# A change to a kernel

A Trainium2 kernel in raw Bass. Each change is traced through the code before it is run; then its result is given, and at the end why.

## The inputs

From the reference program:

~~~python
kernel_name = 'mk_gnn_ffn_d2_gnn_r8_8d4dd6'
~~~

The reference program's inputs, by name, type and shape:

~~~text
x: float32 [6250, 256]
src: int32 [206250]
dst: int32 [206250]
edge_attr_3: float32 [206250, 3]
L0_gnn_W: float32 [256, 256]
L0_gnn_a_src: float32 [8, 32]
L0_gnn_a_dst: float32 [8, 32]
L0_gnn_edge_W: float32 [256, 3]
L0_gnn_edge_b: float32 [256]
L0_gnn_bias: float32 [256]
L0_ffn_Wr: float32 [256, 8]
L0_ffn_br: float32 [8]
L0_ffn_ln_g: float32 [8, 256]
L0_ffn_ln_b: float32 [8, 256]
L0_ffn_W1: float32 [8, 256, 1024]
L0_ffn_b1: float32 [8, 1024]
L0_ffn_W2: float32 [8, 1024, 256]
L0_ffn_b2: float32 [8, 256]
L1_gnn_W: float32 [256, 256]
L1_gnn_attn_l: float32 [1, 8, 32]
L1_gnn_attn_r: float32 [1, 8, 32]
L1_gnn_bias: float32 [256]
L1_ffn_gate_w: float32 [256, 8]
L1_ffn_gate_b: float32 [8]
L1_ffn_w1: float32 [8, 256, 1024]
L1_ffn_b1: float32 [8, 1024]
L1_ffn_w2: float32 [8, 1024, 256]
L1_ffn_b2: float32 [8, 256]
~~~

## The kernel

This version passes the check below. Parts that the changes do not touch are left out, as marked.

~~~python
from contextlib import ExitStack
import numpy as np
import concourse.bass as bass
from concourse import mybir
F32 = mybir.dt.float32
BF16 = mybir.dt.bfloat16
I32 = mybir.dt.int32
I16 = mybir.dt.int16
ALU = mybir.AluOpType
ACT = mybir.ActivationFunctionType
AX_X = mybir.AxisListType.X
P = 128
N, D, E = 6250, 256, 206250
HEADS, DH = 8, 32
NT = -(-N // P)
NP = NT * P
ROW = D + HEADS
PROJ = D + 2 * HEADS
G = 512
CH = G // P
NG = -(-E // G)
GT = -(-NG // P)
E_FULL = (NG - 1) * G
E_LAST = E - E_FULL
W = GT * P
WIN = 32
# ... lines 27 to 33 stand in the diff
MAXSTEP = -(-(MAXSLOT - 3 * SB) // (2 * SB))
RING = 5
REC = 3 * G + 1
PARTS = 12
# ... lines 38 to 42 left out
assert MAXSLOT <= (2 * MAXSTEP + 3) * SB and (2 * MAXSTEP + 4) * SB <= TL and PARTS * 8 == K3
def semaphores(nc, ctx, prefix):
# ... lines 45 to 48 left out
    def sem(name):
        taken.append(nc.alloc_semaphore(prefix + name))
        return taken[-1]
    ctx.callback(retire)
    return sem
def hold(eng, sem, value, passed):
    eng.wait_ge(sem, value)
    eng.sem_inc(passed, 1)
def plan_phase(nc, io, dr):
    with ExitStack() as ctx:
        sb = lambda n, s, d: ctx.enter_context(nc.sbuf_tensor("pl_" + n, s, d))
        ps = lambda n, s: ctx.enter_context(nc.psum_tensor("pl_" + n, s, F32))
        sem = semaphores(nc, ctx, "pl_")
        FULL = GT - 1
        LEFT = NG - FULL * P
        dst_i = sb("dst_i", [P, GT, G], I32)
        d16 = sb("d16", [P, GT, G], I16)
        attr = sb("attr", [P, GT, G, 3], F32)
        part = sb("part", [P, GT, PARTS, G], BF16)
        ends_i = sb("ends_i", [1, 2, W], I32)
# ... lines 69 to 75 stand in the diff
        grow = sb("grow", [1, 8, W], F32)
        junk = sb("junk", [P, W], F32)
        gq = sb("gq", [P, 2, ST], F32)
        gqi = sb("gqi", [P, ST], I32)
        valid = sb("valid", [P, ST], F32)
        val = sb("val", [P, 4, ST], F32)
        kk = sb("kk", [P, ST], F32)
        blkf = sb("blkf", [P, ST, 2], F32)
        blki = sb("blki", [P, ST, 2], I32)
        flg = sb("flg", [P, ST, 2], F32)
        nbf = sb("nbf", [1, 4], F32)
        nbi = sb("nbi", [1, 4], I32)
        ds = sb("ds", [P, ST, 2 * G], I32)
        es = sb("es", [P, ST, P, 2 * CH], I32)
        df = sb("df", [P, ST, G], F32)
        ne = sb("ne", [P, G - 1], F32)
        rec = sb("rec", [P, ST, REC], BF16)
        ps_b = ps("ps_b", [P, 5, 512])
        s_in, s_end, s_attr, s_pad, s_const, s_z, s_dsp = (sem(n) for n in ("in", "end", "attr", "pad", "const", "z", "dsp"))
# ... lines 95 to 101 stand in the diff
            nc.gpsimd.memset(one[:, :], 1.0).then_inc(s_const, 1)
            nc.gpsimd.iota(giota[:, :], pattern=[[1, W]], base=0, channel_multiplier=0,
                           allow_small_or_imprecise_dtypes=True).then_inc(s_const, 1)
            nc.gpsimd.iota(sid[:, :], pattern=[[P, ST]], base=0, channel_multiplier=1,
# ... lines 106 to 112 stand in the diff
            pool.wait_ge(s_gq, 1)
            pool.wait_ge(s_dsp, 16 * 6)
            for c in range(ST):
                pool.indirect_dma_start(ds[:, c, :], None, dr["dsp"].rearrange("g w e -> g (w e)"),
                                        bass.IndirectOffsetOnAxis(gqi[:, c:c + 1], 0)).then_inc(s_ds[c], 16)
            for t in range(GT):
# ... lines 119 to 122 left out
        def _(sp):
            sp.wait_ge(s_pad, 1)
            v = io["dst"]
            with nc.allow_non_contiguous_dma(reason="the first and the last word of every group, once"):
                sp.dma_start(ends_i[0:1, 0, 0:NG], v[0:E:G].rearrange("(a r) -> a r", a=1)).then_inc(s_end, 16)
                sp.dma_start(ends_i[0:1, 1, 0:NG - 1], v[G - 1:E_FULL:G].rearrange("(a r) -> a r", a=1)).then_inc(s_end, 16)
                sp.dma_start(ends_i[0:1, 1, NG - 1:NG], v[E - 1:E].rearrange("(a r) -> a r", a=1)).then_inc(s_end, 16)
            for n, name in ((1, "dst"), (0, "src")):
                v = io[name]
                sp.dma_start(dr["dsp"][0:NG - 1, n, :], v[0:E_FULL].rearrange("(g e) -> g e", e=G)).then_inc(s_dsp, 16)
                sp.dma_start(dr["dsp"][NG - 1:NG, n, 0:E_LAST], v[E_FULL:E].rearrange("(g e) -> g e", g=1)).then_inc(s_dsp, 16)
                sp.dma_start(dr["dsp"][NG - 1:NG, n, E_LAST:G], pad_i[0:1, n, E_LAST:G]).then_inc(s_dsp, 16)
            sp.wait_ge(s_dsp, 16 * 6)
            sp.dma_start(dst_i[:, 0:FULL, :], dr["dsp"][0:FULL * P, 1, :].rearrange("(t p) e -> p t e", p=P)).then_inc(s_in, 16)
            sp.dma_start(dst_i[0:LEFT, FULL, :], dr["dsp"][FULL * P:NG, 1, :]).then_inc(s_in, 16)
            sp.wait_ge(s_d16, 1)
            for t in range(GT):
                n = P if t < FULL else LEFT
                sp.dma_start(dr["grp"][t * P:t * P + n, :, 1, :],
                             d16[0:n, t, :].unsqueeze(1).to_broadcast([n, PARTS, G])).then_inc(s_st, 16)
            for c in range(ST):
                sp.wait_ge(s_es, c + 1)
# ... lines 145 to 152 stand in the diff
            for c in range(ST):
                sp.wait_ge(s_rec, c + 1)
                sp.dma_start(dr["rec"][c * P:(c + 1) * P, :], rec[:, c, :]).then_inc(s_st, 16)
            sp.wait_ge(s_st, 16 * N_STORES)
        @block.scalar
        def _(act):
            act.wait_ge(s_pad, 2)
            v = io["edge_attr_3"]
            for t in range(FULL):
# ... lines 162 to 176 stand in the diff
                nc.scalar.copy(part[:, t, 0:3, :], attr[:, t, :, :].rearrange("p e c -> p c e")).then_inc(s_hi, 1)
            act.wait_ge(s_ones, 2)
            for t in range(GT):
                act.wait_ge(s_res, t + 1)
                nc.scalar.copy(part[:, t, 4:7, :], attr[:, t, :, :].rearrange("p e c -> p c e")).then_inc(s_mid, 1)
            for t in range(GT):
                n = P if t < FULL else LEFT
                act.wait_ge(s_lo, t + 1)
                act.dma_start(dr["grp"][t * P:t * P + n, :, 0, :], part[0:n, t, :, :].bitcast(I16)).then_inc(s_st, 16)
# ... lines 186 to 193 left out
        def _(v):
            steps = [0]
            def done(ins):
                steps[0] += 1
                ins.then_inc(s_chain, 1)
                v.wait_ge(s_chain, steps[0])
# ... lines 200 to 226 left out
            v.sem_inc(s_row, 1)
# ... lines 228 to 233 left out
            v.sem_inc(s_gq, 1)
# ... lines 235 to 272 left out
def node_phase(nc, io, dr, layer):
    first = layer == 0
    with ExitStack() as ctx:
        sb = lambda n, s, d: ctx.enter_context(nc.sbuf_tensor(f"n{layer}_" + n, s, d))
        ps = lambda n, s: ctx.enter_context(nc.psum_tensor(f"n{layer}_" + n, s, F32))
        sem = semaphores(nc, ctx, f"n{layer}_")
        U = 7
# ... lines 280 to 297 left out
        hp = sb("hp", [P, U, 3, D], BF16)
# ... lines 299 to 301 left out
        a2p = sb("a2p", [P, NT, 3, HEADS], BF16)
# ... lines 303 to 309 left out
        s_st = [sem(f"st{k}") for k in range(U)]
# ... lines 311 to 429 left out
        def _(v):
            steps = [0]
            def done(ins):
                steps[0] += 1
                ins.then_inc(s_chain, 1)
                v.wait_ge(s_chain, steps[0])
# ... lines 436 to 443 left out
            v.sem_inc(s_amat, 1)
# ... lines 445 to 455 left out
            v.sem_inc(s_var, 1)
# ... lines 457 to 463 left out
            def parts(t):
# ... lines 465 to 469 left out
                nc.vector.tensor_tensor(hr[:, k, :], row[:, k, 0:D], hp[:, k, 0, :], ALU.subtract).then_inc(s_r1, 1)
                v.wait_ge(s_r1, t + 1)
                nc.vector.tensor_copy(hp[:, k, 1, :], hr[:, k, :]).then_inc(s_p1, 1)
            def logits(t):
# ... lines 474 to 484 left out
            if not first:
                v.wait_ge(s_a2, NT)
                nc.vector.tensor_copy(a2p[:, :, 0, :], a2f[:, :, :]).then_inc(s_a2s, 1)
                v.wait_ge(s_a2s, 1)
                done(nc.vector.tensor_tensor(a2r[:, :, :], a2f[:, :, :], a2p[:, :, 0, :], ALU.subtract))
                nc.vector.tensor_copy(a2p[:, :, 1, :], a2r[:, :, :]).then_inc(s_a2s, 1)
                v.wait_ge(s_a2s, 2)
                nc.vector.tensor_tensor(a2p[:, :, 2, :], a2r[:, :, :], a2p[:, :, 1, :], ALU.subtract).then_inc(s_a2s, 1)
def edge_phase(nc, io, dr, layer):
    first = layer == 0
    with ExitStack() as ctx:
        sb = lambda n, s, d: ctx.enter_context(nc.sbuf_tensor(f"e{layer}_" + n, s, d))
        ps = lambda n, s: ctx.enter_context(nc.psum_tensor(f"e{layer}_" + n, s, F32))
        sem = semaphores(nc, ctx, f"e{layer}_")
        OHW = SB * CH * WIN
# ... lines 500 to 510 stand in the diff
        eidx = sb("eidx", [P, 2, SB, 2 * CH], I32)
        ns = sb("ns", [P, 2, SB + 1], F32)
        nid = sb("nid", [K3, 2, SB], F32)
        dn = sb("dn", [P, SB, CH], F32)
# ... lines 515 to 521 stand in the diff
        link = sb("link", [1, 2, HEADS * LINKS + 1], F32)
        y = sb("y", [COLS, G], F32)
        bmax = sb("bmax", [COLS, G], F32)
        mx = sb("mx", [COLS, G], F32)
        z = sb("z", [COLS, G], F32)
        wT = sb("wT", [COLS, G], F32)
# ... lines 528 to 532 left out
        mcol = sb("mcol", [1, 2, COLS], F32)
        alog = sb("alog", [P, CH, COLS], F32)
        cf = sb("cf", [COLS, 2], F32)
        res = sb("res", [P, KEEP + 1, ROW], F32)
        cs = sb("cs", [P, ROW], F32)
        if first:
            hp = sb("hp", [K3, RING, D], BF16)
            w_st = sb("w_st", [4, D], F32)
            w_rest = sb("w_rest", [4, D], F32)
            w_part = sb("w_part", [4, 3, D], BF16)
            w_enc = sb("w_enc", [K3, D], BF16)
            adst = sb("adst", [P, 2], F32)
            hmask = sb("hmask", [P, 2, HEADS], F32)
            hwide = sb("hwide", [P, 2, WIDE], F32)
            encr = sb("encr", [P, 2, G], F32)
            u = sb("u", [P, 2, 2, G], F32)
            lk, fmax, near = sb("lk", [COLS, G], F32), sb("fmax", [COLS, G], F32), mx
            nodes, lags = miota, pm
# ... lines 551 to 557 stand in the diff
        ps_X = ps("ps_X", [P, 512])
        ps_o = ps("ps_o", [P, 512])
# ... lines 560 to 566 stand in the diff
            sem(n) for n in ("X", "y", "lk", "f", "b", "turn", "q", "f8", "mr", "mc", "al", "d", "col", "phi", "phb", "cf", "m"))
        s_z, s_exp, s_wt, s_wc, s_sc, s_cs, s_o, s_ev, s_out = (sem(n) for n in ("z", "exp", "wt", "wc", "sc", "cs", "o", "ev", "out"))
        s_pv, s_pp, s_pa, s_ps, s_pg = (sem(n) for n in ("pv", "pp", "pa", "ps", "pg"))
# ... lines 570 to 588 stand in the diff
        block = ctx.enter_context(nc.Block())
        @block.sync
        def _(sp):
            sp.dma_start(nbi[0:1, :], dr["nblk"][:, :]).then_inc(s_nb, 16)
            sp.dma_start(tab[0:1, :], dr["blk"].rearrange("(a r) c -> a (r c)", a=1)).then_inc(s_nb, 16)
            if first:
                with nc.allow_non_contiguous_dma(reason="a 256 x 3 matrix and attention columns transposed, once"):
# ... lines 596 to 606 stand in the diff
                sp.dma_start(ns[:, k, :], dr["nsf"][bass.ds(t, SB + 1)].partition_broadcast(P)).then_inc(s_ns[k], 16)
            def flags(t, k):
                sp.dma_start(fr[:, k, :], dr["rec"][bass.ds(t, SB), :].unsqueeze(1).to_broadcast([SB, HEADS, REC])).then_inc(s_fr[k], 16)
# ... lines 610 to 674 stand in the diff
        def _(pool):
            nc.gpsimd.memset(ident[:, :], 0.0).then_inc(s_const, 1)
            nc.gpsimd.memset(one[:, :], 1.0).then_inc(s_const, 1)
# ... lines 678 to 680 left out
            nc.gpsimd.iota(miota[:, :], pattern=[[1, WIN]], base=0, channel_multiplier=0,
                           allow_small_or_imprecise_dtypes=True).then_inc(s_const, 1)
            nc.gpsimd.iota(pm[:, :], pattern=[[-1, WIN]], base=0, channel_multiplier=1,
# ... lines 684 to 694 left out
            def gather(k, s):
                for j in range(CH):
                    pool.indirect_dma_start(rows[:, k, s, j, :], None, dr["table"][:, :],
                                            bass.IndirectOffsetOnAxis(eidx[:, k, s, j:j + 1], 0)).then_inc(s_rows[k], 16)
# ... lines 699 to 702 left out
            steps = steps_of(pool)
            def phase(b, k, turn):
                hold(pool, s_ei[k], turn * 16 + 16, s_pg)
                for s in range(SB):
                    hold(pool, s_o, b * SB + (O0 + s + 1), s_pg)
                    gather(k, s)
# ... lines 709 to 713 left out
        def _(pe):
            pe.wait_ge(s_const, 9 if first else 6)
            pe.wait_ge(s_ready, 1)
            if first:
                pe.wait_ge(s_we, 16 * 9)
            pe.sem_inc(s_o, O0)
            def enc(b, s, h):
# ... lines 721 to 730 left out
                nc.tensor.matmul(ps_hd[:, h, :], hp[:, ring(s), h * P:(h + 1) * P], ohT[:, par(s), :],
                                 start=True, stop=True).then_inc(s_hd, 1)
# ... lines 733 to 735 left out
            def score(b, s, h, last):
                if last:
                    hold(pe, s_u, (b * SB + s) * 2 + (h + 1), s_pp)
                nc.tensor.matmul(ps_X[0:COLS, :], hwide[:, h, COLS - HEADS * (s + 1):2 * COLS - HEADS * (s + 1)], u[:, par(s), h, :],
                                 start=(s == 0 and h == 0), stop=False, skip_group_check=True).then_inc(s_xa, 1)
            def score_owner(b, s):
                hold(pe, s_oht, b * SB + (s + 1), s_pp)
                nc.tensor.matmul(ps_X[0:COLS, :], aw[:, ring(s), COLS - HEADS * (s + 1):2 * COLS - HEADS * (s + 1)], ohT[:, par(s), :],
                                 start=(s == 0), stop=False, skip_group_check=True).then_inc(s_xa, 1)
# ... lines 745 to 762 left out
            def logits(b):
# ... lines 764 to 794 left out
            def phase(b, k, pre, turn):
                m, n = b + 1, b + 2
                for s in range(SB):
                    total(b, k, s)
                    if pre and s == 2:
                        free_scores(n)
                    if first and pre:
                        for h in range(2):
                            enc(n, s, h)
                            if s >= 2:
                                score(n, s - 2, h, False)
                    if turn and s == 1:
                        logits(m)
                    if not first and pre and s >= 2:
                        score_owner(n, s - 2)
                    if turn and s == 4:
                        turned(m)
                    if turn and s == 7:
                        columns(m)
                    if turn and s == 10:
                        weights(m, 1 - k)
                if pre:
                    for s in range(SB - 2, SB):
                        if first:
                            score(n, s, 0, True)
                            score(n, s, 1, True)
                        else:
                            score_owner(n, s)
# ... lines 823 to 830 left out
            steps = steps_of(pe)
# ... lines 832 to 840 left out
        def _(act):
            act.wait_ge(s_ready, 1)
            act.sem_inc(s_ev, EV0)
# ... lines 844 to 848 left out
            def sources(b, k, turn):
                hold(act, s_rows[k], turn * N_ROWS + N_ROWS, s_pa)
                nc.scalar.copy(alog[:, :, :].rearrange("p j (s h) -> p s j h", h=HEADS), rows[:, k, :, :, D:ROW]).then_inc(s_al, 1)
            def leak(b):
                hold(act, s_X, b + 1, s_pa)
                nc.scalar.activation(y[:, :], ps_X[0:COLS, :], ACT.Copy, scale=0.2).then_inc(s_y, 1)
            def fade(b):
                hold(act, s_d, b + 1, s_pa)
                nc.scalar.activation(phi[0:1, :], dphi[0:1, :], ACT.Exp).then_inc(s_phi, 1)
            def power(b):
                hold(act, s_z, b + 1, s_pa)
                nc.scalar.activation(wT[:, :], z[:, :], ACT.Exp).then_inc(s_exp, 1)
            def place(b, k):
                hold(act, s_wt, b + 1, s_pa)
                nc.scalar.copy(rows[:, k, :, :, D:ROW], ps_w[:, k, :, 0:COLS].rearrange("p j (s h) -> p s j h", h=HEADS)).then_inc(s_wc, 1)
# ... lines 864 to 876 stand in the diff
                        sources(m, 1 - k, turns)
                        leak(m)
                    if turn and s == 6:
                        fade(m)
                    if turn and s == 9:
                        power(m)
# ... lines 883 to 890 stand in the diff
            power(0)
            place(0, 0)
# ... lines 893 to 905 stand in the diff
            def done(ins):
                steps[0] += 1
                ins.then_inc(s_init, 1)
                v.wait_ge(s_init, steps[0])
# ... lines 910 to 912 left out
            nc.vector.memset(res[:, :, :], 0.0)
# ... lines 914 to 921 left out
            if first:
# ... lines 923 to 925 left out
                v.sem_inc(s_ready, 1)
                v.wait_ge(s_w, 48)
                done(nc.vector.tensor_copy(w_part[:, 0, :], w_st[:, :]))
                done(nc.vector.tensor_tensor(w_rest[:, :], w_st[:, :], w_part[:, 0, :], ALU.subtract))
                done(nc.vector.tensor_copy(w_part[:, 1, :], w_rest[:, :]))
                done(nc.vector.tensor_tensor(w_rest[:, :], w_rest[:, :], w_part[:, 1, :], ALU.subtract))
                nc.vector.tensor_copy(w_part[:, 2, :], w_rest[:, :]).then_inc(s_wp, 1)
            else:
                done(nc.vector.memset(aw[:, :, :], 0.0))
                done(nc.vector.tensor_copy(nodes, miota[:, :]))
                done(nc.vector.tensor_copy(lags, pm[:, :]))
                v.sem_inc(s_ready, 1)
            def node_ids(b, k, turn):
                hold(v, s_ns[k], turn * 16 + 16, s_pv)
                nc.vector.tensor_scalar(nid[:, k, :], ns[0:K3, k, 1:SB + 1], q3[0:K3, 0:1], None, ALU.add).then_inc(s_nid, 1)
                hold(v, s_nid, b + 1, s_pv)
            def owners(b, k, s, p):
                t = b * SB + s
# ... lines 944 to 950 stand in the diff
                    hold(v, s_relu, t * 2 + (h + 1), s_pv)
                    hold(v, s_hd, t * 2 + (h + 1), s_pv)
                    if not isinstance(t, int) or t >= 2:
                        hold(v, s_xa, t * 2 + (h - 3), s_pv)
                    nc.vector.scalar_tensor_tensor(u[:, p, h, :], encr[:, h, :], adst[:, h:h + 1], ps_hd[:, h, :],
                                                   ALU.add, ALU.mult).then_inc(s_u, 1)
            def distances(b, k, turn):
                hold(v, s_ei[k], turn * 16 + 16, s_pv)
                hold(v, s_ns[k], turn * 16 + 16, s_pv)
                nc.vector.tensor_tensor(dn[:, :, :], eidx[:, k, :, CH:2 * CH], ns[:, k, 1:SB + 1].unsqueeze(2).to_broadcast([P, SB, CH]),
                                        ALU.subtract).then_inc(s_dn, 1)
                nc.vector.tensor_tensor(dd[:, :], ns[:, k, 1:SB + 1], ns[:, k, 0:SB], ALU.subtract).then_inc(s_dn, 1)
            def one_hots(b, k):
                hold(v, s_dn, b * 2 + 2, s_pv)
                nc.vector.tensor_tensor(oh[:, k, 0:OHW].rearrange("p (x m) -> p x m", m=WIN),
# ... lines 966 to 970 left out
            def largest(b):
                hold(v, s_y, b + 1, s_pv)
                nc.vector.tensor_tensor(lk[:, :], ps_X[0:COLS, :], y[:, :], ALU.max).then_inc(s_lk, 1)
# ... lines 974 to 980 left out
            def chain(b, k):
                nc.vector.tensor_copy(row_of(qrow)[:, :, 0], row_of(mrow)[:, :, LINKS - 2]).then_inc(s_q, 1)
                hold(v, s_turn, b + 1, s_pv)
                nc.vector.tensor_copy(row_of(qrow)[:, :, 1:LINKS - 1].rearrange("a h (s n) -> a n s h", n=2),
                                      ps_s[0:1, 0:2 * COLS].rearrange("a (n s h) -> a n s h", n=2, h=HEADS)).then_inc(s_q, 1)
# ... lines 986 to 994 left out
            def peaks(b, k):
                hold(v, s_col, b + 1, s_pv)
                nc.vector.tensor_copy(cf[:, :], ps_s[0:COLS, CF:CF + 2]).then_inc(s_cf, 1)
# ... lines 998 to 1000 left out
                nc.vector.scalar_tensor_tensor(mx[:, :], fr[:, k, 2 * G + 1:REC], cf[:, 1:2], near[:, :], ALU.add, ALU.max).then_inc(s_m, 1)
                hold(v, s_m, b * 2 + 2, s_pv)
                nc.vector.tensor_tensor(z[:, :], lk[:, :], mx[:, :], ALU.subtract).then_inc(s_z, 1)
            def carried(b):
                hold(v, s_ev, b * SB + EV0, s_pv)
                last = kept(SB - 1)
                nc.vector.tensor_tensor(cs[0:WIN, 0:D].rearrange("p (h c) -> p h c", h=HEADS), res[0:WIN, last, 0:D].rearrange("p (h c) -> p h c", h=HEADS),
                                        ps_s[0:WIN, PH:PH + HEADS].unsqueeze(2).to_broadcast([WIN, HEADS, DH]), ALU.mult).then_inc(s_cs, 1)
                nc.vector.tensor_tensor(cs[0:WIN, D:ROW], res[0:WIN, last, D:ROW], ps_s[0:WIN, PH:PH + HEADS], ALU.mult).then_inc(s_cs, 1)
            def scaled(b, k, s):
# ... lines 1011 to 1013 left out
                nc.vector.tensor_tensor(part, part, ps_w[:, k, :, s * HEADS:(s + 1) * HEADS].unsqueeze(3).to_broadcast([P, CH, HEADS, DH]), ALU.mult).then_inc(s_sc, 1)
            ahead = 1 if first else 0
            def phase(b, k, pre, turn, turns, next_turns):
                m, n = b + 1, b + 2
                if pre:
                    node_ids(n, k, next_turns)
                if first and pre:
                    owners(n, k, 0, par(0))
                carried(b)
                for s in range(SB):
                    if s + 2 < SB:
                        scaled(b, k, s + 2)
                    elif turn:
                        scaled(m, 1 - k, s + 2 - SB)
                    if pre and s + ahead < SB:
                        owners(n, k, s + ahead, par(s + ahead))
                    if first and pre:
                        products(n, s, par(s))
                    if turn and s == 0:
                        distances(m, 1 - k, turns)
                    if turn and s == 1:
                        largest(m)
                    if turn and s == 2:
                        runs_forth(m, 1 - k, turns)
                    if turn and s == 3:
                        runs_back(m, 1 - k)
                    if turn and s == 5:
                        chain(m, 1 - k)
                    if turn and s == 8:
                        peaks(m, 1 - k)
                    if turn and s == 9:
                        one_hots(m, 1 - k)
# ... lines 1046 to 1068 left out
            steps = steps_of(v)
# ... lines 1070 to 1084 left out
R = 7
XW = D + 2
# ... lines 1087 to 1089 left out
def ffn_phases(nc, io, dr, layer, src, rows_in, out):
    first = layer == 0
# ... lines 1092 to 1099 left out
    with ExitStack() as outer:
# ... lines 1101 to 1103 left out
        with ExitStack() as ctx:
            sb = lambda n, s, d: ctx.enter_context(nc.sbuf_tensor(f"r{layer}_" + n, s, d))
            ps = lambda n, s: ctx.enter_context(nc.psum_tensor(f"r{layer}_" + n, s, F32))
            sem = semaphores(nc, ctx, f"r{layer}_")
# ... lines 1108 to 1123 left out
            zero = sb("zero", [P, 8 * XW], F32)
# ... lines 1125 to 1146 left out
            s_xg, s_t, s_xT, s_l, s_lg, s_pick, s_cnt, s_slot, s_sc, s_pp, s_pa, s_pv, s_soft, s_exp, s_in = (
                sem(n) for n in ("xg", "t", "xT", "l", "lg", "pick", "cnt", "slot", "sc", "pp", "pa", "pv", "soft", "exp", "in"))
            s_kept, s_w1 = sem("kept"), sem("w1")
# ... lines 1150 to 1216 left out
            def _(pe):
# ... lines 1218 to 1225 left out
                def logits(i, k):
# ... lines 1227 to 1256 left out
            def _(v):
                steps = [0]
# ... lines 1259 to 1401 left out
        with ExitStack() as ctx:
            sb = lambda n, s, d: ctx.enter_context(nc.sbuf_tensor(f"x{layer}_" + n, s, d))
            ps = lambda n, s: ctx.enter_context(nc.psum_tensor(f"x{layer}_" + n, s, F32))
            sem = semaphores(nc, ctx, f"x{layer}_")
# ... lines 1406 to 1426 left out
            s_const, s_t, s_xT, s_h, s_act, s_y, s_yc, s_pp, s_pa, s_pv, s_ps = (
# ... lines 1428 to 1438 left out
            def _(sp):
                def load(b, k):
                    e = sp.value_load(tab_i[0:1, bass.ds(b, 1)], min_val=0, max_val=EXP - 1)
                    one = lambda name: io[name][bass.ds(e, 1)]
                    sp.dma_start(xin[:, k, :, :], xb[bass.ds(b * TB, TB), :].rearrange("(s p) d -> p s d", p=P)).then_inc(s_ldx[k], 16)
                    if first:
                        sp.dma_start(lng[:, k, :], one("L0_ffn_ln_g").rearrange("a (p c) -> (a p) c", c=DC)).then_inc(s_ldx[k], 16)
                        sp.dma_start(lnb[:, k, :], one("L0_ffn_ln_b").rearrange("a (p c) -> (a p) c", c=DC)).then_inc(s_ldx[k], 16)
                    sp.dma_start(w1[:, k, :, :], one(names["w1"]).rearrange("a (p c) f -> (a p) c f", c=DC)).then_inc(s_ldw[k], 16)
                    sp.dma_start(w2[:, k, :, :], one(names["w2"]).rearrange("a (p j) d -> (a p) j d", j=FC)).then_inc(s_ldw[k], 16)
                    sp.dma_start(b1[:, k, :], one(names["b1"]).rearrange("a (p j) -> (a p) j", j=FC)).then_inc(s_ldw[k], 16)
                    sp.dma_start(b2[:, k, :], one(names["b2"]).rearrange("a d -> (a d)").partition_broadcast(P)).then_inc(s_ldw[k], 16)
# ... lines 1451 to 1520 left out
            def _(act):
                act.sem_inc(s_act, 4)
# ... lines 1523 to 1530 left out
            def _(v):
# ... lines 1532 to 1539 left out
                def rows_of(k, noted):
                    nc.vector.scalar_tensor_tensor(idf[:, 0, :], xin[:, k, :, D], 0.0, spare[:, :], ALU.is_equal, ALU.mult).then_inc(s_ix, 1)
# ... lines 1542 to 1549 left out
                v.sem_inc(s_yc, 1)
# ... lines 1551 to 1555 left out
                with v.Fori(0, pairs) as i:
                    for k in range(2):
# ... lines 1558 to 1570 left out
                        else:
# ... lines 1572 to 1579 left out
                            for n in range(3):
                                hold(v, s_fl, i * 8 + (4 * k + n + 4), s_pv)
                                nc.vector.copy_predicated(part, flag[:, n, :, :],
                                                          bound[:, n, :].unsqueeze(1).to_broadcast([P, SUB, D])).then_inc(s_fl, 1)
                            hold(v, s_fl, i * 8 + (4 * k + 7), s_pv)
                            hold(v, s_gx[k], i * n_sc + n_sc, s_pv)
                            nc.vector.tensor_tensor(part, part, xr[:, k, :, :], ALU.add).then_inc(s_add, 1)
                        hold(v, s_free, i * 2 + (k + 2), s_pv)
                        rows_of(1 - k, i * 8 + (4 * k + 4))
# ... lines 1589 to 1595 stand in the diff
                            ("xb", [(max_blocks(2) + 4) * TB + 2 * P, XW], F32)):
        dr[name] = nc.dram_tensor("sc_" + name, shape, dt).ap()
    return dr
def build(nc, io, out):
    dr = scratch(nc)
# ... lines 1601 to 1611 left out
def kernel(**inputs):
# ... lines 1613 to 1615 left out
    arrays, io = {}, {}
    for name in _INS:
        a = np.ascontiguousarray(inputs[name])
        arrays[f"in_{name}_dram"] = a
        io[name] = nc.dram_tensor(f"in_{name}_dram", a.shape, mybir.dt.from_np(a.dtype), kind="ExternalInput").ap()
# ... lines 1621 to 1624 left out
~~~

## The check

Each version is built for the chip and then run in the instruction-level simulator with its race detector on. The run must end, and the outputs must be finite and agree with the reference within bounds. A version can fail by a data race, a semaphore race, a deadlock, NaN or inf, wrong values, a read of memory that it has not written, or a refusal by the build. The simulator fills memory that was never written with NaN and refuses most reads of bytes that still belong to an earlier tile.

## Change 1, to the kernel above

~~~diff
--- before.py
+++ after.py
@@ -27,7 +27,6 @@
 K3 = 3 * WIN
 SB = 13
 COLS = SB * HEADS
-BEHIND = 31
 MAXSLOT = NG + (N - 1) // WIN
 ST = 5
 TL = ST * P
@@ -69,7 +68,6 @@
         pad_i = sb("pad_i", [1, 2, G], I32)
         zero = sb("zero", [P, 7 * ROW], F32)
         zbf = sb("zbf", [WIN, 3 * D], BF16)
-        npad = sb("npad", [1, BEHIND], I32)
         one = sb("one", [1, P], F32)
         giota = sb("giota", [P, W], F32)
         sid = sb("sid", [P, ST], F32)
@@ -95,7 +93,7 @@
         s_d16, s_rec, s_ones, s_hi, s_res, s_mid, s_lo = (sem(n) for n in ("d16", "rec", "ones", "hi", "res", "mid", "lo"))
         s_row, s_bc, s_chain, s_gq, s_es, s_df, s_tabs, s_st = (sem(n) for n in ("row", "bc", "chain", "gq", "es", "df", "tabs", "st"))
         s_ds = [sem(f"ds{c}") for c in range(ST)]
-        N_STORES = 8 + 2 + 2 + GT + GT + 2 * ST + 6
+        N_STORES = 8 + 2 + GT + GT + 2 * ST + 5
         block = ctx.enter_context(nc.Block())
         @block.gpsimd
         def _(pool):
@@ -106,7 +104,6 @@
                            allow_small_or_imprecise_dtypes=True).then_inc(s_const, 1)
             nc.gpsimd.memset(zero[:, :], 0.0).then_inc(s_z, 1)
             nc.gpsimd.memset(zbf[:, :], 0.0).then_inc(s_z, 1)
-            nc.gpsimd.memset(npad[:, :], NP).then_inc(s_z, 1)
             nc.gpsimd.memset(part[:, :, 3:PARTS:4, :], 0.0).then_inc(s_ones, 1)
             pool.wait_ge(s_ones, 1)
             nc.gpsimd.memset(part[:, :, 3, :], 1.0).then_inc(s_ones, 1)
@@ -145,8 +142,7 @@
                 sp.dma_start(dr["eslot"][c * P:(c + 1) * P, :, :], es[:, c, :, :]).then_inc(s_st, 16)
             sp.wait_ge(s_tabs, 1)
             with nc.allow_non_contiguous_dma(reason="a few hundred slots, once"):
-                sp.dma_start(dr["blk"][0:TL, 0:2].rearrange("(t p) c -> p t c", p=P), blki[:, :, :]).then_inc(s_st, 16)
-                sp.dma_start(dr["blk"][BEHIND:BEHIND + TL, 2:3].rearrange("(t p) c -> p t c", p=P), blki[:, :, 1:2]).then_inc(s_st, 16)
+                sp.dma_start(dr["blk"].rearrange("(t p) c -> p t c", p=P), blki[:, :, :]).then_inc(s_st, 16)
                 sp.dma_start(dr["flg"].rearrange("(t p) c -> p t c", p=P), flg[:, :, :]).then_inc(s_st, 16)
                 sp.dma_start(dr["nsf"][1:1 + TL].rearrange("(t p c) -> p t c", p=P, c=1), blkf[:, :, 1:2]).then_inc(s_st, 16)
             sp.dma_start(dr["nblk"][:, :], nbi[0:1, :]).then_inc(s_st, 16)
@@ -162,15 +158,12 @@
                 act.dma_start(attr[:, t, :, :], v[t * P * G:(t + 1) * P * G, :].rearrange("(p e) c -> p e c", p=P)).then_inc(s_attr, 16)
             act.dma_start(attr[0:LEFT - 1, FULL, :, :], v[FULL * P * G:E_FULL, :].rearrange("(p e) c -> p e c", e=G)).then_inc(s_attr, 16)
             act.dma_start(attr[LEFT - 1:LEFT, FULL, 0:E_LAST, :], v[E_FULL:E, :].rearrange("(p e) c -> p e c", p=1)).then_inc(s_attr, 16)
-            act.wait_ge(s_z, 3)
+            act.wait_ge(s_z, 2)
             for j in range(7):
                 act.dma_start(dr["agg"][j * 7 * P:(j + 1) * 7 * P, :].rearrange("(p j) d -> p (j d)", p=P), zero[:, :]).then_inc(s_st, 16)
             act.dma_start(dr["agg"][NP:NP + WIN, :], zero[0:WIN, 0:ROW]).then_inc(s_st, 16)
             act.dma_start(dr["hp"][NP:NP + WIN, :, :].rearrange("n c d -> n (c d)"), zbf[:, :]).then_inc(s_st, 16)
             act.dma_start(dr["a2p"][NP:NP + WIN, :, :].rearrange("n c d -> n (c d)"), zbf[:, 0:3 * HEADS]).then_inc(s_st, 16)
-            with nc.allow_non_contiguous_dma(reason="a few words, once"):
-                act.dma_start(dr["blk"][0:BEHIND, 2:3].rearrange("r c -> c r"), npad[0:1, :]).then_inc(s_st, 16)
-                act.dma_start(dr["blk"][TL:TL + BEHIND, 0:2], zero[0:BEHIND, 0:2].bitcast(I32)).then_inc(s_st, 16)
             act.dma_start(dr["nsf"][0:1].rearrange("(a b) -> a b", a=1), zero[0:1, 0:1]).then_inc(s_st, 16)
             act.wait_ge(s_attr, 16 * (FULL + 2))
             for t in range(GT):
@@ -500,11 +493,12 @@
         SELW = SB * WIN
         WIDE = 2 * COLS - HEADS
         KEEP = 6
+        PLACES = RING if first else SB
         PAD_M = P - WIN
         ident = sb("ident", [P, P], F32)
         one = sb("one", [1, P], F32)
         nbi = sb("nbi", [1, 4], I32)
-        tab = sb("tab", [1, (TL + BEHIND) * 3], I32)
+        tab = sb("tab", [1, TL * 2], I32)
         q3 = sb("q3", [P, 1], F32)
         miota = sb("miota", [P, WIN], F32)
         pm = sb("pm", [P, WIN], F32)
@@ -515,7 +509,7 @@
         dd = sb("dd", [P, SB], F32)
         oh = sb("oh", [P, 2, OHW + PAD_M], F32)
         sel = sb("sel", [P, 2, SELW + PAD_M], F32)
-        at = sb("at", [K3, RING, 2, G], I16)
+        at = sb("at", [K3, PLACES, 2 if first else 1, G], I16)
         ohT = sb("ohT", [K3, 2, G], BF16)
         rows = sb("rows", [P, 2, SB, CH, ROW], F32)
         fr = sb("fr", [COLS, 2, REC], BF16)
@@ -551,7 +545,7 @@
             ps_enc = ps("ps_enc", [P, 512])
             ps_hd = ps("ps_hd", [P, 2, 512])
         else:
-            aw = sb("aw", [K3, RING, WIDE], BF16)
+            aw = sb("aw", [K3, PLACES, WIDE], BF16)
             ps_k, ps_f, ps_i = ps("ps_k", [P, 512]), ps("ps_f", [P, 512]), ps("ps_i", [P, 512])
             lk, fmax, near = ps_k[0:COLS, :], ps_f[0:COLS, :], ps_f[0:COLS, :]
             nodes, lags = ps_i[:, 0:WIN], ps_i[:, WIN:2 * WIN]
@@ -560,7 +554,7 @@
         ps_w = ps("ps_w", [P, 2, CH, P])
         ps_s = ps("ps_s", [P, 512])
         s_nb, s_const, s_w, s_wp, s_we, s_init, s_ready = (sem(n) for n in ("nb", "const", "w", "wp", "we", "init", "ready"))
-        s_ld = [sem(f"ld{r}") for r in range(RING)]
+        s_ld = [sem(f"ld{r}") for r in range(PLACES)]
         s_ei, s_ns, s_fr, s_rows = ([sem(f"{n}{k}") for k in range(2)] for n in ("ei", "ns", "fr", "rows"))
         s_nid, s_dn, s_oht, s_enc, s_hd, s_relu, s_u, s_xa = (sem(n) for n in ("nid", "dn", "oht", "enc", "hd", "relu", "u", "xa"))
         s_X, s_y, s_lk, s_f, s_b, s_turn, s_q, s_f8, s_mr, s_mc, s_al, s_d, s_col, s_phi, s_phb, s_cf, s_m = (
@@ -570,19 +564,46 @@
         N_LD = 32
         N_ROWS = 16 * SB * CH
         EV0, O0, OUT0 = 10, SB, 16
+        LAG, LEAD = 2, 4
         CF, PH = 2 * COLS, 2 * COLS + 2
         PER = 2 if first else 1
         row_of = lambda tile: tile[0:1, :].rearrange("a (h x) -> a h x", h=HEADS)
         def ring(s):
-            return s % 4 if s < 12 else 4
+            return s if not first else s % 4 if s < 12 else 4
         def loads_of(b, s):
-            return b * (3 * N_LD) + (s // 4 + 1) * N_LD if s < 12 else b * N_LD + N_LD
+            return b * (3 * N_LD) + (s // 4 + 1) * N_LD if first and s < 12 else b * N_LD + N_LD
         def kept(s):
             return s % KEEP if s < 2 * KEEP else KEEP
         def since(s):
             return SB - KEEP if s < KEEP else KEEP if s < 2 * KEEP else SB
         def behind(s):
-            return 5 if s < 4 else 4 if s < 12 else SB
+            return SB if not first else 5 if s < 4 else 4 if s < 12 else SB
+        why = "the planning stage writes only groups and starts of windows that lie inside their arrays"
+        def group_and_node(eng, t):
+            _, vals = nc.values_load_multi_w_load_instructions(tab[0:1, bass.ds(t * 2, 2)], engines=[eng.engine], min_val=0, max_val=NP,
+                                                               skip_runtime_bounds_check_because=why)
+            return (nc.s_assert_within(vals[0], 0, NG - 1, skip_runtime_bounds_check_because=why),
+                    nc.s_assert_within(vals[1], 0, NP, skip_runtime_bounds_check_because=why))
+        def first_node(eng, t):
+            _, vals = nc.values_load_multi_w_load_instructions(tab[0:1, bass.ds(t * 2 + 1, 1)], engines=[eng.engine], min_val=0, max_val=NP,
+                                                               skip_runtime_bounds_check_because=why)
+            return nc.s_assert_within(vals[0], 0, NP, skip_runtime_bounds_check_because=why)
+        def load(eng, r, g, n):
+            if first:
+                eng.dma_start(at[:, r, :, :].rearrange("q c e -> q (c e)"),
+                              dr["grp"][bass.ds(g, 1), :, :, :].rearrange("a m c e -> a m (c e)").to_broadcast([K3 // PARTS, PARTS, 2 * G])
+                              ).then_inc(s_ld[r], 16)
+                eng.dma_start(hp[:, r, :], dr["hp"][bass.ds(n, WIN), :, :].rearrange("n p d -> (n p) d")).then_inc(s_ld[r], 16)
+            else:
+                eng.dma_start(at[:, r, 0, :], dr["grp"][bass.ds(g, 1), 0, 1, :].to_broadcast([K3, G])).then_inc(s_ld[r], 16)
+                with nc.allow_non_contiguous_dma(reason="eight logits of a node's three parts"):
+                    eng.dma_start(aw[:, r, COLS - HEADS:COLS], dr["a2p"][bass.ds(n, WIN), :, :].rearrange("n p d -> (n p) d")).then_inc(s_ld[r], 16)
+        def store(eng, t, s, passed):
+            if not isinstance(t, int) or t > 0:
+                hold(eng, s_out, t * 16 + OUT0, passed)
+            hold(eng, s_ev, t + (1 + EV0), passed)
+            n = first_node(eng, t)
+            eng.dma_start(dr["agg"][bass.ds(n, WIN), :], res[0:WIN, kept(s), :]).then_inc(s_out, 16)
         def steps_of(eng):
             eng.wait_ge(s_nb, 32)
             return eng.value_load(nbi[0:1, 0:1], min_val=1, max_val=MAXSTEP)
@@ -596,11 +617,6 @@
                     sp.dma_start(w_st[0:3, :], io["L0_gnn_edge_W"].rearrange("o c -> c o")).then_inc(s_w, 16)
                     sp.dma_start(adst[:, :], io["L0_gnn_a_dst"].rearrange("(k g) d -> (g d) k", k=2)).then_inc(s_w, 16)
                 sp.dma_start(w_st[3:4, :], io["L0_gnn_edge_b"].rearrange("(a o) -> a o", a=1)).then_inc(s_w, 16)
-            def entry(t):
-                why = "the planning stage writes only groups and starts of windows that lie inside their arrays"
-                _, vals = nc.values_load_multi_w_load_instructions(tab[0:1, bass.ds(t * 3, 3)], engines=[sp.engine], min_val=0, max_val=NP,
-                                                                   skip_runtime_bounds_check_because=why)
-                return [nc.s_assert_within(x, 0, NG - 1 if c == 0 else NP, skip_runtime_bounds_check_because=why) for c, x in enumerate(vals)]
             def tables(t, k):
                 with nc.allow_non_contiguous_dma(reason="an edge's numbers go to the partition that its row goes to"):
                     sp.dma_start(eidx[:, k, :, :], dr["eslot"][bass.ds(t, SB), :, :].rearrange("t p c -> p t c")).then_inc(s_ei[k], 16)
@@ -610,65 +626,58 @@
                 sp.dma_start(link[0:1, k, 0:HEADS * LINKS].rearrange("a (h x) -> a h x", h=HEADS)[:, :, 1:LINKS - 1],
                              dr["flg"][bass.ds(t, SB), :].rearrange("(a t) c -> a (t c)", a=1).unsqueeze(1).to_broadcast([1, HEADS, 2 * SB])
                              ).then_inc(s_fr[k], 16)
-            def load(r, g, n):
-                if first:
-                    sp.dma_start(at[:, r, :, :].rearrange("q c e -> q (c e)"),
-                                 dr["grp"][bass.ds(g, 1), :, :, :].rearrange("a m c e -> a m (c e)").to_broadcast([K3 // PARTS, PARTS, 2 * G])
-                                 ).then_inc(s_ld[r], 16)
-                    sp.dma_start(hp[:, r, :], dr["hp"][bass.ds(n, WIN), :, :].rearrange("n p d -> (n p) d")).then_inc(s_ld[r], 16)
-                else:
-                    sp.dma_start(at[:, r, 1, :], dr["grp"][bass.ds(g, 1), 0, 1, :].to_broadcast([K3, G])).then_inc(s_ld[r], 16)
-                    with nc.allow_non_contiguous_dma(reason="eight logits of a node's three parts"):
-                        sp.dma_start(aw[:, r, COLS - HEADS:COLS], dr["a2p"][bass.ds(n, WIN), :, :].rearrange("n p d -> (n p) d")).then_inc(s_ld[r], 16)
-            def store(t, s, n):
-                hold(sp, s_out, t * 16 - (32 * SB - OUT0), s_ps)
-                hold(sp, s_ev, t - (BEHIND - 1 - EV0), s_ps)
-                sp.dma_start(dr["agg"][bass.ds(n, WIN), :], res[0:WIN, kept((s - BEHIND) % SB), :]).then_inc(s_out, 16)
             sp.wait_ge(s_ready, 1)
             for b in range(2):
                 tables(b * SB, b)
                 flags(b * SB, b)
             sp.wait_ge(s_nb, 32)
-            for t in range(2 * SB):
-                s = t % SB
-                if t >= behind(s):
-                    sp.wait_ge(s_hd if first else s_xa, (t - behind(s) + 1) * PER)
-                g, n, _ = entry(t)
-                load(ring(s), g, n)
-                if first and t == 3:
-                    sp.wait_ge(s_wp, 1)
-                    for k in range(3):
-                        for i in range(3):
-                            sp.dma_start(w_enc[12 * k + 4 * i:12 * k + 4 * i + 4, :], w_part[:, k, :]).then_inc(s_we, 16)
-                if t == SB + 6:
-                    sp.wait_ge(s_lk, 1)
-                    sp.wait_ge(s_dn, 2)
-                    tables(2 * SB, 0)
-            sp.sem_inc(s_out, OUT0)
+            if first:
+                for t in range(2 * SB):
+                    s = t % SB
+                    if t >= behind(s):
+                        sp.wait_ge(s_hd, (t - behind(s) + 1) * PER)
+                    g, n = group_and_node(sp, t)
+                    load(sp, ring(s), g, n)
+                    if t == 3:
+                        sp.wait_ge(s_wp, 1)
+                        for k in range(3):
+                            for i in range(3):
+                                sp.dma_start(w_enc[12 * k + 4 * i:12 * k + 4 * i + 4, :], w_part[:, k, :]).then_inc(s_we, 16)
+                    if t == SB + 6:
+                        sp.wait_ge(s_lk, 1)
+                        sp.wait_ge(s_dn, 2)
+                        tables(2 * SB, 0)
+            else:
+                sp.sem_inc(s_out, OUT0)
+                sp.wait_ge(s_lk, 1)
+                sp.wait_ge(s_dn, 2)
+                tables(2 * SB, 0)
             steps = steps_of(sp)
             def phase(b, k):
                 for s in range(SB):
-                    t = b * SB + (2 * SB + s)
-                    hold(sp, s_hd if first else s_xa, t * PER - (behind(s) - 1) * PER, s_ps)
-                    g, n, back = entry(t)
-                    load(ring(s), g, n)
-                    store(t, s, back)
+                    t = b * SB + s
+                    if first:
+                        ahead = t + 2 * SB
+                        hold(sp, s_hd, ahead * PER - (behind(s) - 1) * PER, s_ps)
+                        g, n = group_and_node(sp, ahead)
+                        load(sp, ring(s), g, n)
+                    else:
+                        store(sp, t, s, s_ps)
                     if s == 2:
                         hold(sp, s_z, b + 1, s_ps)
-                        flags(t - 2, k)
+                        flags((b + 2) * SB, k)
                     if s == 6:
                         hold(sp, s_lk, b + 2, s_ps)
                         hold(sp, s_dn, b * 2 + 4, s_ps)
-                        tables(t + (SB - 6), 1 - k)
+                        tables((b + 3) * SB, 1 - k)
             phase(0, 0)
             with sp.Fori(0, steps) as i:
                 for q in range(2):
                     phase(i * 2 + (1 + q), 1 - q)
-            for j in range(BEHIND):
-                t = steps * (2 * SB) + (3 * SB + j)
-                _, _, back = entry(t)
-                store(t, j % SB, back)
-            hold(sp, s_out, steps * (32 * SB) + (16 * SB + 16 * BEHIND + OUT0), s_ps)
+            if not first:
+                for j in range(2 * SB):
+                    store(sp, steps * (2 * SB) + (SB + j), j % SB, s_ps)
+                hold(sp, s_out, steps * (32 * SB) + (48 * SB + OUT0), s_ps)
             hold(sp, s_ei[1], steps * 16 + 32, s_ps)
             hold(sp, s_ns[1], steps * 16 + 32, s_ps)
         @block.gpsimd
@@ -864,13 +873,26 @@
             def evict(b, s):
                 t = b * SB + s
                 hold(act, s_o, t + (1 + O0), s_pa)
-                if not isinstance(t, int) or t + BEHIND - 2 * SB + 1 >= since(s):
-                    hold(act, s_out, t * 16 + 16 * (BEHIND - 2 * SB + 2 - since(s)), s_pa)
+                if not first and (not isinstance(t, int) or t >= since(s)):
+                    hold(act, s_out, t * 16 + (16 + OUT0 - 16 * since(s)), s_pa)
                 nc.scalar.copy(res[0:WIN, kept(s), :], ps_o[0:WIN, 0:ROW]).then_inc(s_ev, 1)
-            def phase(b, k, pre, turn, turns):
+            def store_behind(b, s):
+                t = b * SB + s - LAG
+                if not isinstance(t, int) or t >= 0:
+                    store(act, t, (s - LAG) % SB, s_pa)
+            def load_ahead(b, s):
+                t = b * SB + (2 * SB + s + LEAD)
+                hold(act, s_xa, t - (SB - 1), s_pa)
+                g, n = group_and_node(act, t)
+                load(act, ring((s + LEAD) % SB), g, n)
+            def phase(b, k, pre, turn, turns, ahead):
                 m, n = b + 1, b + 2
                 for s in range(SB):
                     evict(b, s)
+                    if first:
+                        store_behind(b, s)
+                    elif ahead:
+                        load_ahead(b, s)
                     if first and pre:
                         relu(n, s)
                     if turn and s == 1:
@@ -883,8 +905,13 @@
                     if turn and s == 10:
                         place(m, 1 - k)
             if first:
+                act.sem_inc(s_out, OUT0)
                 for s in range(SB):
                     relu(0, s)
+            else:
+                for t in range(SB):
+                    g, n = group_and_node(act, t)
+                    load(act, ring(t), g, n)
             sources(0, 0, 0)
             leak(0)
             fade(0)
@@ -893,13 +920,25 @@
             if first:
                 for s in range(SB):
                     relu(1, s)
+            else:
+                for t in range(SB, 2 * SB + LEAD):
+                    act.wait_ge(s_xa, t - SB + 1)
+                    g, n = group_and_node(act, t)
+                    load(act, ring(t % SB), g, n)
             steps = steps_of(act)
-            phase(0, 0, True, True, 0)
+            phase(0, 0, True, True, 0, True)
             with act.Fori(0, steps) as i:
-                phase(i * 2 + 1, 1, True, True, i + 1)
-                phase(i * 2 + 2, 0, True, True, i + 1)
-            phase(steps * 2 + 1, 1, False, True, steps + 1)
-            phase(steps * 2 + 2, 0, False, False, 0)
+                phase(i * 2 + 1, 1, True, True, i + 1, True)
+                phase(i * 2 + 2, 0, True, True, i + 1, True)
+            phase(steps * 2 + 1, 1, False, True, steps + 1, False)
+            phase(steps * 2 + 2, 0, False, False, 0, False)
+            if first:
+                for s in range(SB - LAG, SB):
+                    store(act, steps * (2 * SB) + (2 * SB + s), s, s_pa)
+                hold(act, s_out, steps * (32 * SB) + (48 * SB + OUT0), s_pa)
+            else:
+                for r in range(PLACES):
+                    hold(act, s_ld[r], steps * (2 * N_LD) + (4 if r < LEAD else 3) * N_LD, s_pa)
         @block.vector
         def _(v):
             steps = [0]
@@ -944,7 +983,7 @@
                 hold(v, s_ld[ring(s)], loads_of(b, s), s_pv)
                 if not isinstance(t, int) or t >= 2:
                     hold(v, s_hd if first else s_xa, t * PER - PER, s_pv)
-                nc.vector.tensor_scalar(ohT[:, p, :], at[:, ring(s), 1, :], nid[:, k, s:s + 1], None, ALU.is_equal).then_inc(s_oht, 1)
+                nc.vector.tensor_scalar(ohT[:, p, :], at[:, ring(s), 1 if first else 0, :], nid[:, k, s:s + 1], None, ALU.is_equal).then_inc(s_oht, 1)
             def products(b, s, p):
                 t = b * SB + s
                 for h in range(2):
@@ -1589,7 +1628,7 @@
 def scratch(nc):
     dr = {}
     for name, shape, dt in (("dsp", [NG, 2, G], I32), ("grp", [NG, PARTS, 2, G], I16), ("eslot", [TL, P, 2 * CH], I32),
-                            ("rec", [TL, REC], BF16), ("blk", [TL + BEHIND, 3], I32), ("nsf", [1 + TL], F32),
+                            ("rec", [TL, REC], BF16), ("blk", [TL, 2], I32), ("nsf", [1 + TL], F32),
                             ("flg", [TL, 2], F32), ("nblk", [1, 4], I32),
                             ("table", [NP, ROW], F32), ("hp", [NP + WIN, 3, D], BF16), ("a2p", [NP + WIN, 3, HEADS], BF16),
                             ("agg", [NP + WIN, ROW], F32), ("x2", [NP + TB, D], F32), ("x3", [NP + TB, D], F32),
~~~

### Trace

1. The diff, in order.
 - Constants and planning: `BEHIND` goes. `npad`, its memset and its `s_z` increment go. `blk` becomes `[TL, 2]`, written by one DMA. `N_STORES` changes, and the wait on `s_z` drops from 3 to 2.
 - Edge buffers: `PLACES` is 5 in layer 0 and 13 otherwise. `tab` is `[1, TL*2]`. `at`, `aw` and `s_ld` are resized.
 - Helpers: `ring`, `loads_of`, `behind`, `group_and_node`, `first_node`, `load` and `store` now take an engine.
 - Sync queue: layer 0 keeps the loads and the second layer keeps the stores.
 - Scalar queue: `store_behind` in layer 0, and in the second layer `load_ahead` plus two prologue load loops. Final holds are added.
 - Vector: index of `at`. Scratch: shape of `blk`.

2. Planning counts. NG = 403, GT = 4, ST = 5, TL = 640. The new `N_STORES` is 8+2+4+4+10+5 = 33. The stores on `s_st` are agg 8, hp and a2p 2, grp 4+4, eslot 5, rec 5, blk/flg/nsf/nblk 4, and the nsf zero 1, which is 33. `s_z` receives one increment each from `zero` and `zbf`, so 2 is right. `blki [P, ST, 2]` fills all 640 rows of `blk`, so the removed tail and head fills leave no unwritten row.

3. Space. In the second layer `at` goes from 10240 to 13312 bytes a partition, `aw` from 2000 to 5200, and `tab` from 8052 to 5120, a net +3340. Layer 0 carries `hp`, `u`, `encr`, `lk`, `fmax` and weight tiles, above 24000 bytes that the second layer lacks. It fits before the change and shrinks now, so the second layer stays below it. The 8 additional `s_ld` semaphores bring the visible edge list to about 67, below the 256 on the core, of which some are reserved.

4. Is a place in `at`/`aw` overwritten while still read? The second prologue loop loads t = 13..29 after `act.wait_ge(s_xa, t - SB + 1)`. At t = 13 that is 1, so slot 0's matmul is done, and it read `aw` and followed the one-hot that read `at`. `load_ahead(b, s)` at b = 0, s = 0 loads t = 30 into place 4 after `s_xa >= 18`, so slot 17, the last user of place 4, is done. At s = 12, t = 42 and place 3 waits for 30, covering slot 29. Closed by `hold(act, s_xa, t - (SB - 1), s_pa)`.

5. Do those holds deadlock? At s = 9 the hold asks for slot 13(b+2), whose `score_owner` the tensor queue issues at step 2. At s = 12 it asks for slot 3 of that block, issued at step 5. The prologue's last wait is 17, slots 0..16, all loaded before it. The tensor prologue lines are left out. Layer 0 has `relu(1, s)` at the same place after `place(0, 0)`, which is consistent with block 1 being fed there, though it does not prove the order of the left-out lines.

6. Final `s_ld` counts. The loads number 13 + 17 + 13(1 + 2·steps) = 43 + 26·steps. Places 0..3 get 4 + 2·steps and the others 3 + 2·steps, times 32. This matches the final holds. The largest t at 22 steps is 614, inside 640.

7. Layer 0 stores. `store_behind` handles t-2. `hold(eng, s_out, t * 16 + OUT0)` makes every earlier store complete before the next. Before `evict` of t, store t-3 has been issued, so stores through t-4 have landed. `since` is at least 6, so the overwritten `res` place is free. `s_ev >= t + 11` covers the copy itself. The total is 26·steps + 39 stores, and the final hold is 416·steps + 624 + 16. It agrees.

8. Second-layer stores. Evict waits for 16 + 16(t + 1 - since), which is store t - since landed. The sync queue issues 13(1 + 2·steps) stores in its phases and 26 afterwards, again 26·steps + 39. The epilogue starts at t = 26·steps + 13, directly after the last phase. It closes.

9. `tables(2 * SB, 0)` in the second-layer prologue now waits only for `s_lk` 1 and `s_dn` 2, without the earlier `s_xa` wait. Could it overwrite `eidx` place 0 under the gathers? `largest(0)` waits for `s_y`. `leak(0)` follows `sources(0, 0, 0)` on the scalar queue, which holds `s_rows[0]` at the full `N_ROWS`. The gathers have completed. `s_dn` 2 covers `distances(0)`. The `node_ids` read is chained ahead through `s_oht`, `s_xa` and the scores. Closed by the `s_rows` hold.

10. Who orders the scalar queue's first read of `tab`? In the second layer the sync queue issues `sp.dma_start(tab[0:1, :], dr["blk"]...).then_inc(s_nb, 16)`, whose completion is signalled through `s_nb`. The scalar queue starts with `act.wait_ge(s_ready, 1)` and `act.sem_inc(s_ev, EV0)`. Its new loop `for t in range(SB): g, n = group_and_node(act, t)` then loads two registers from `tab[0:1, t*2 : t*2+2]`. Its only printed wait on `s_nb` is in `steps_of(act)`, after the first loop and after the t = 13..29 loop.

11. Does `s_ready` carry that order? `v.sem_inc(s_ready, 1)` follows vector memsets and copies chained on `s_init`: `aw`, `nodes`, `lags`. No printed vector line before it waits for `s_nb`. The sync queue itself follows `sp.wait_ge(s_ready, 1)` with a separate `sp.wait_ge(s_nb, 32)` before its reads, and that wait was not carried to the scalar queue with the moved loads. Lines 844-848 of the scalar block and 914-921 of the vector block are left out. The former must hold `relu`, and the unchanged scalar code had no use of `tab`.

12. Could something later supply the order? The read at t = 0 comes straight after `s_ready`, before any hold on `s_X`, `s_rows` or `s_xa`. The Trainium skill's DMA page says data has landed only once the full semaphore increment has arrived, so issue by another engine proves nothing. Memsets of `res` and `aw` take microseconds, so the bytes probably have landed and the values are plausible. The read and the DMA write stay unordered all the same.

13. Layer 0 has no such gap. Its first scalar read of `tab` is `first_node` inside `store`, after `steps_of(act)` has waited for `s_nb` 32.

14. The vector index `1 if first else 0` matches `load`, which writes `at[:, r, 0, :]` in the second layer. `loads_of` gives b·32 + 32 for one load per block per place. Both close.

15. Weighing. Counts, reuse distances and space close. The one fault on the printed lines is the second layer's first scalar reads of `tab` with no order after the DMA that fills it. It holds on every schedule unless a left-out line waits for `s_nb`. Unwritten values would need an unusually late DMA, so the forecast is a data race on `tab` at the first `group_and_node(act, 0)`.

Verdict before the run: it fails with a data race (chance of passing: 36 in 100).

### Result

The version failed with a data race.

~~~text
RaceCondition: Single-core race (core 0)
READ(e1_tab) without proper synchronization with prior op WRITE(e1_tab) that updates e1_nb to 32, but this READ only waited on e1_nb >= 0 since its last clear or decrement (115 increments before that are not counted). The prior op is SDMA packets on HWDGE queue of SP (qSPDynamicHW) engines 0 (#1578 on engine 0).
Prior Instruction I-14727 :  SP DMACopy out=[dt.int32@e1_tab_set:[[1280, 1], [1, 1280]]] in=[dt.int32@sc_blk_set:[[1280, 1], [1, 1280]]] queue=qSPDynamicHW mode=Copy oob_is_err=True cce_op=AluOpType.bypass single_packet=False ant_dge_precooked=True  update:S[e1_nb]+=16
Current Instruction I-18615 : ACT TensorLoad out=[R[Activation_tmp_load_e1_tab_18613], R[Activation_tmp_load_e1_tab_18614]] in=[dt.int32@e1_tab_set:[[1280, 1], [1, 2]]] 
Prior Instruction Traceback:
  File 
~~~

## Trying a fix

Step 10 found this: READ(e1_tab) by ACT I-18615 is the two-word load of group_and_node(act, 0), having waited on e1_nb >= 0, while SP DMA I-14727 brings e1_nb to 32. The scalar queue needs that 32 before its first second-layer load; layer 0 reads after steps_of(act).

~~~diff
--- before.py
+++ after.py
@@ -910,4 +910,5 @@
                     relu(0, s)
             else:
+                act.wait_ge(s_nb, 32)
                 for t in range(SB):
                     g, n = group_and_node(act, t)
~~~

Both DMAs on s_nb are issued at the head of the sync queue and make exactly 32, so the wait orders every scalar read of tab and cannot deadlock. It changes no count and no space. The remaining risk is a second fault behind this first read: the moved loads, their reuse waits and the final holds in the second layer have not yet run. Those closed in the trace, apart from left-out prologue lines, so a pass is likely. Chance of passing: 83 in 100.

The patched version passed the check.

The run confirms that waiting for 32 on `s_nb` removes the race on `tab`, and that no second fault hid behind it in the simulator; the patched version was not run on a chip. The wait adds just the missing order and keeps the loads on the scalar queue. It gives up only their possible start before both `s_nb` DMAs complete. The printed lines show no other place to mend.

## Why change 1 failed

The rule is the one that the Trainium skill's DMA page gives: only the full increment means that all the data has landed. Before the change the sync queue did every read of `tab`, behind its own `sp.wait_ge(s_nb, 32)`, and the scalar queue used no `tab`.

On a chip nothing orders the early read either, so a late DMA would put stale words into the load addresses. The setup probably hides this (not run).

The trace in hindsight. Step 1 is false in one detail: it says that `ring`, `loads_of` and `behind` now take an engine, but in the diff only `group_and_node`, `first_node`, `load` and `store` do. This does not touch the verdict. Steps 10 to 12 decided it, and they hold. The recounts agree: 33 planning stores, +3340 bytes, 43 + 26·steps loads, 26·steps + 39 stores. Steps 10 to 12 leaned on left-out scalar and vector lines; the failing run settles that none supplied the order. Step 5 leaned on left-out tensor lines, and step 12's "probably have landed" is an estimate. The patched version supports steps 4 to 9 in the simulator only.

To carry over. When DMA issue that reads its addresses from an SBUF table moves to another engine's queue, check that the new queue's first read is ordered after the table's full completion count, by its own wait or by a wait on something that another queue signals after such a wait. The wait left on the old queue alone, or one later on the new queue, does not cover it.
